# A change to a kernel

A Trainium2 kernel in raw Bass. Each change is traced through the code before it is run; then its result is given, and at the end why.

## The inputs

From the reference program:

~~~python
kernel_name = 'mk_lm_tower_d1_tok_ids768_r4_bb73b2'
~~~

The reference program's inputs, by name, type and shape:

~~~text
x: int32 [64, 128]
L0_tok_emb: float32 [50257, 192]
L0_attn_W_qkv: float32 [192, 4608]
L0_attn_b_qkv: float32 [4608]
L0_attn_W_proj: float32 [1536, 192]
L0_attn_b_proj: float32 [192]
L0_ffn_switch_w: float32 [192, 8]
L0_ffn_switch_b: float32 [8]
L0_ffn_w1: float32 [8, 192, 768]
L0_ffn_b1: float32 [8, 768]
L0_ffn_w2: float32 [8, 768, 192]
L0_ffn_b2: float32 [8, 192]
~~~

## The kernel

This version passes the check below. Parts that the changes do not touch are left out, as marked.

~~~python
from contextlib import ExitStack
import concourse.bass as bass
from concourse import mybir
ALU = mybir.AluOpType
ACT = mybir.ActivationFunctionType
AX = mybir.AxisListType
F32 = mybir.dt.float32
F16 = mybir.dt.float16
BF16 = mybir.dt.bfloat16
I32 = mybir.dt.int32
U16 = mybir.dt.uint16
U8 = mybir.dt.uint8
P = 128
B, T = 64, 128
N = B * T
D = 192
HEADS = 8
HD = HEADS * D
DH = D // 2
DT = D // 3
TQ = HD // P
GT = T // HEADS
G = N // GT
TG = G // P
CG = P // GT
UNIT = 2
CU = P // UNIT
CHUNKS = (G + 1 + CG - 1) // CG
E = 8
F = 768
FC = F // P
CAP = int(1.25 * N / E)
HALF = GT // 2
MS = 4
MU = MS * CG
FILLS = 8
EPS = 1e-5
NOWHERE = 65536.0
PAD = 65535
NCOL = 28
TILE = 32
SLOTS = 12 * TILE
SPARE = 3
GID, RANKZ, KIND = GT, GT + 1, GT + 2
FROM = GT + 4
BIG = FROM + GT
BYTES = BIG + 2
PAY = BYTES + 2 * T
def build(nc, x, emb, w_qkv, b_qkv, w_proj, b_proj, sw, sb_, w1, b1, w2, b2, out):
    ctx = ExitStack()
    with ctx:
        def sb(name, shape, dt=F32):
            return ctx.enter_context(nc.sbuf_tensor(name, shape, dt))
        def sem(name):
            return ctx.enter_context(nc.semaphore(name))
        bx_d = nc.dram_tensor("bx_d", (CHUNKS * P, 2 * D + 1), F32, kind="Internal").ap()
# ... lines 57 to 59 left out
        AREA = 2 * 3 * HD
        area = sb("area", [P, AREA])
        wqk_s = area[:, 0:3 * HD].rearrange("p (c n) -> p c n", c=3)
        wv_s = area[:, 3 * HD:9 * HD // 2].rearrange("p (c n) -> p c n", c=3)
        bv_s = area[:, 9 * HD // 2:11 * HD // 2]
        wproj_s = sb("wproj_s", [DH, 2 * HEADS, D])
        bproj_s = sb("bproj_s", [1, D])
        bqk_in = sb("bqk_in", [2 * TQ, P])
        bqk = sb("bqk", [P, 2, TQ])
# ... lines 69 to 72 left out
        WORK = 8192
        work = sb("work", [P, WORK])
        ident = sb("ident", [P, P])
        ident_h = sb("ident_h", [P, P], F16)
        ones = sb("ones", [P, P])
        ones_h = sb("ones_h", [P, P], F16)
# ... lines 79 to 83 left out
        lead_h = sb("lead_h", [P, P], F16)
        iota_ru = sb("iota_ru", [P, P], F16)
        iota_rb = sb("iota_rb", [P, P], F16)
# ... lines 87 to 93 left out
        row_i = sb("row_i", [P, 8], I32)
# ... lines 95 to 127 left out
        slot_i = sb("slot_i", [P, 1], I32)
        pay = sb("pay", [P, TG, PAY], F16)
# ... lines 130 to 140 left out
        mult = sb("mult", [P, 1])
# ... lines 142 to 154 left out
        xt = sb("xt", [P, 3, P])
# ... lines 156 to 169 left out
        mrow = sb("mrow", [P, P])
# ... lines 171 to 180 left out
        banks = [ctx.enter_context(nc.psum_tensor(f"bank{i}", [P, 512], F32)) for i in range(8)]
        mm = banks[0:4]
        PV_BANK = (1, 3, 0, 2)
        ps_s = banks[4:6]
        ps_t = banks[6]
        ps_m = banks[7]
        ps_y = ps_m[:, 0:D]
        ps_xt = ps_t[:, 0:3 * P]
        ps_bqk = ps_s[1][:, 0:2 * TQ]
# ... lines 190 to 204 left out
        RB = 8
        NB = B // RB
# ... lines 207 to 210 left out
        def cut(base, n):
            a = used[0]
            used[0] += n
            assert used[0] <= base.shape[1]
            return base[:, a:a + n]
# ... lines 216 to 222 left out
        q_hi = at_q[:, 0:HEADS * P].rearrange("p (g j r) -> p g j r", g=CG, j=HEADS)
# ... lines 224 to 227 left out
        VP = used[0]
# ... lines 229 to 231 left out
        ot = at_q[0:DH, :].rearrange("p (h j t) -> p h j t", h=2, j=HEADS)
# ... lines 233 to 268 left out
        s_bqkv_in = sem("s_bqkv_in")
        s_bqk_mm = sem("s_bqk_mm")
        s_bv_mm = sem("s_bv_mm")
        s_bv = sem("s_bv")
        s_bqk = sem("s_bqk")
# ... lines 274 to 288 left out
        s_moved = sem("s_moved")
# ... lines 290 to 297 left out
        s_xt = sem("s_xt")
# ... lines 299 to 321 left out
        s_fill_out = sem("s_fill_out")
# ... lines 323 to 329 left out
        s_extra = sem("s_extra")
# ... lines 331 to 355 left out
        s_yo_act = sem("s_yo_act")
        s_yo_dve = sem("s_yo_dve")
# ... lines 358 to 360 left out
        s_pool_steps = sem("s_pool_steps")
        block = ctx.enter_context(nc.Block())
        @block.sync
        def _(sp):
            sp.sem_inc(s_v_moved, 128)
            sp.sem_inc(s_bx_out, 16)
            sp.sem_inc(s_pt, 1)
            sp.sem_inc(s_cur_in, 16)
            sp.sem_inc(s_yo_act, 2)
            sp.sem_inc(s_yo_dve, 2)
            sp.dma_start(x_i[0:B, :], x).then_inc(s_x_in, 16)
            sp.dma_start(x_i[B:2 * B, :], x).then_inc(s_x_in, 16)
            for h in range(2):
                sp.dma_start(wv_s[DT * h:DT * (h + 1), :, :],
                             w_qkv[:, 2 * HD + h * HD // 2:2 * HD + (h + 1) * HD // 2].rearrange("(c p) n -> p c n", c=3)).then_inc(s_wqkv_in, 16)
            for h in range(2):
                sp.dma_start(wqk_s[DT * h:DT * (h + 1), :, :], w_qkv[:, h * HD:(h + 1) * HD].rearrange("(c p) n -> p c n", c=3)).then_inc(s_wqkv_in, 16)
            sp.wait_ge(s_moved, 16)
            sp.dma_start(w1_s[0:DH, 1, :, :], w1[:, DH:D, :].rearrange("e p f -> p e f")).then_inc(s_w1_in, 16)
            for h in range(2):
                sp.dma_start(w1_s[DH:DH + 1, h, :, :], b1.rearrange("(o e) f -> o e f", o=1)).then_inc(s_w1_in, 16)
            sp.dma_start(b2_s[:, :], b2).then_inc(s_w2_in, 16)
            sp.wait_ge(s_counts, 1)
            n = sp.value_load(counts_i[0:1, 0:1], min_val=1, max_val=CHUNKS)
            with sp.Fori(0, n) as c:
                for i in range(2):
                    sp.wait_ge(s_dve_tiles, c * 11 + 2 * i + 2)
                    sp.sem_inc(s_sp_steps, 1)
                    for j in (2 * i, 2 * i + 1, 2 * i + 4, 2 * i + 5):
                        sp.dma_start(bass.AP(work, VP + j * WORK, [[CG * WORK, GT], [D, CG], [1, D]]), vn[:, j * D:(j + 1) * D]).then_inc(s_v_moved, 16)
            for f in range(FC):
                sp.dma_start(w2_s[:, f, :, :], w2.rearrange("e (c p) d -> c p e d", p=P)[f]).then_inc(s_w2_in, 16)
            sp.wait_ge(s_bz, n)
            sp.sem_inc(s_sp_steps, 1)
            for i in range(FILLS):
                rows = N // FILLS
                sp.dma_start(out_rows[i * rows:(i + 1) * rows, :].rearrange("(p r) d -> p r d", p=P),
                             bz.rearrange("p (r d) -> p r d", r=1).to_broadcast([P, rows // P, D])).then_inc(s_fill_out, 16)
            sp.wait_ge(s_bx_out, n * 16 + 16)
            sp.sem_inc(s_sp_steps, 1)
            with sp.Fori(0, n) as j:
                sp.wait_ge(s_yo_mm, j * 4 + 4)
                sp.sem_inc(s_sp_steps, 1)
                sp.dma_start(bx[:, 0:2 * D + 1], bx_d[bass.ds(j * P, P), :]).then_inc(s_cur_in, 16)
            sp.wait_ge(s_cur_in, n * 16 + 16)
            sp.sem_inc(s_sp_steps, 1)
            sp.wait_ge(s_fill_out, 16 * FILLS)
            sp.nop()
        @block.gpsimd
        def _(pool):
            def iota(out_, pattern, base, mult_):
                return pool.iota(out_, pattern, base=base, channel_multiplier=mult_, allow_small_or_imprecise_dtypes=True)
            iota(row_i[:, 5:6], [[0, 1]], 0, 1)
            pool.memset(c128[:, :], 128.0)
            pool.memset(slot_i[:, :], int(NOWHERE))
            pool.drain().then_inc(s_rows_set, 1)
            iota(ibase[0:B, :], [[1, B]], 1, 0)
            iota(ibase[B:2 * B, :], [[1, B]], 1 + B, 0)
            pool.drain()
            pool.memset(reset_g[:, :, :], 1.0)
            pool.memset(ones_h[:, :], 1.0)
            pool.memset(ident_h[:, :], 0.0)
            pool.drain()
            pool.memset(reset_g[:, :, 0:1], 0.0)
            pool.affine_select(out=ident_h[:, :], in_=ident_h[:, :], compare_op=ALU.not_equal, fill=1.0, base=0,
                               pattern=[[-1, P]], channel_multiplier=1)
            pool.drain()
# ... lines 428 to 434 left out
            pool.tensor_copy(pay[:, :, GID], gid_h[:, :])
            pool.memset(pay[:, :, KIND + 1], 0.0)
            pool.memset(pay[:, :, BIG + 1], 0.0)
            iota(iota_ru[:, :], [[1, GT // UNIT], [0, UNIT], [GT // UNIT, CG]], 1, 0)
            iota(iota_rb[:, :], [[0, GT], [CG, CG]], 1, 0)
            iota(iota_1h[:, :], [[1, P]], 1, 0)
            iota(iota_c[:, :, :], [[0, 2], [1, T]], 1, 0)
            iota(iota_f[:, :], [[1, P]], 0, 0)
# ... lines 443 to 459 left out
            pool.memset(halfm[CU:P, :], -1.0)
            pool.drain()
            pool.memset(minus_half[:, :], -0.5)
            pool.memset(ones[:, :], 1.0)
            pool.memset(ident[:, :], 0.0)
            pool.memset(first[:, :], 0.0)
            pool.memset(lead_h[:, :], 0.0)
            pool.drain()
            pool.memset(xft[DH:DH + 1, 0, :], 1.0)
            pool.drain()
            pool.memset(m16[0:1, 0:1], float(GT))
            pool.memset(flags[:, 0:1], 1.0)
            pool.memset(first[0:1, :], 1.0)
            pool.affine_select(out=ident[:, :], in_=ident[:, :], compare_op=ALU.not_equal, fill=1.0, base=0,
                               pattern=[[-1, P]], channel_multiplier=1)
            for h in range(2):
                lead = lead_h[:, CU * h:CU * (h + 1)].rearrange("p (g k) -> p g k", g=CG)
                pool.affine_select(out=lead, in_=lead, compare_op=ALU.not_equal, fill=1.0, base=0,
                                   pattern=[[-1, CG], [-UNIT * CG, GT // UNIT]], channel_multiplier=1)
            pool.drain().then_inc(s_consts, 1)
            iota(iota_q8[:, :], [[MU, 2]], 0, 1)
            iota(slot_of[:, 0:1], [[0, 1]], 0, 1)
# ... lines 482 to 505 left out
            def deviation(s, count):
                pool.wait_ge(s_var, count)
                pool.sem_inc(s_pool_steps, 1)
                pool.tensor_scalar(s[:, 9:10], s[:, 7:8], EPS, None, ALU.add)
                pool.drain()
                pool.tensor_tensor(s[:, 8:9], s[:, 9:10], minus_half[:, :], ALU.pow).then_inc(s_dev, 1)
            pool.wait_ge(s_counts, 1)
            n = pool.value_load(counts_i[0:1, 0:1], min_val=1, max_val=CHUNKS)
            with pool.Fori(0, n) as c:
                pool.wait_ge(s_id, c + 1)
                pool.sem_inc(s_pool_steps, 1)
                pool.indirect_dma_start(emb_t[:, :], None, emb, bass.IndirectOffsetOnAxis(ap=idi[:, 0:1], axis=0)).then_inc(s_moved, 16)
                deviation(st, c * 2 + 1)
                deviation(st2, c * 2 + 2)
            def chunk_out():
                pool.indirect_dma_start(out_halves, bass.IndirectOffsetOnAxis(ap=slot_i[:, 0:1], axis=0), yo, None,
                                        bounds_check=2 * G - 1, oob_is_err=False).then_inc(s_moved, 16)
            pool.wait_ge(s_w2_in, 16 * (FC + 1))
            with pool.Fori(0, n) as j:
                pool.wait_ge(s_extra, j + 1)
                pool.sem_inc(s_pool_steps, 1)
                for t in range(SPARE):
                    e = pool.value_load(extra_i[0:1, t:t + 1], min_val=0, max_val=E - 1)
                    last = pool.tensor_copy(w2_x[:, t, :, :], w2_s[:, :, bass.ds(e, 1), :].rearrange("p f e d -> p f (e d)"))
                last.then_inc(s_w2_x, 1)
                pool.wait_ge(s_yo_act, j * 2 + 2)
                pool.sem_inc(s_pool_steps, 1)
                pool.wait_ge(s_yo_dve, j * 2 + 2)
                pool.sem_inc(s_pool_steps, 1)
                pool.wait_ge(s_fill_out, 16 * FILLS)
                chunk_out()
            pool.wait_ge(s_az, n)
            pool.sem_inc(s_pool_steps, 1)
            pool.tensor_copy(zt[:, :, :], az[:, :].rearrange("p (r d) -> p r d", r=1).to_broadcast([P, GT, D])).then_inc(s_zt, 1)
            pool.wait_ge(s_zt, 1)
            pool.wait_ge(s_zslot, n)
            pool.sem_inc(s_pool_steps, 1)
            pool.indirect_dma_start(out_groups, bass.IndirectOffsetOnAxis(ap=zslot_i[:, 0:1], axis=0),
                                    zt[:, :, :].rearrange("p r d -> p (r d)"), None,
                                    bounds_check=G - 1, oob_is_err=False).then_inc(s_z_out, 16)
            pool.indirect_dma_start(out_rows, bass.IndirectOffsetOnAxis(ap=bslot_i[0:GT, 0:1], axis=0),
                                    az[0:GT, :], None, bounds_check=N - 1, oob_is_err=False).then_inc(s_z_out, 16)
            pool.wait_ge(s_yo_act, n * 2 + 2)
            pool.sem_inc(s_pool_steps, 1)
            pool.wait_ge(s_yo_dve, n * 2 + 2)
            pool.sem_inc(s_pool_steps, 1)
            chunk_out()
            pool.wait_ge(s_moved, n * 32 + 16)
            pool.sem_inc(s_pool_steps, 1)
            pool.wait_ge(s_z_out, 32)
            pool.nop()
        @block.scalar
        def _(se):
            se.dma_start(bqk_in[:, :], b_qkv[0:2 * HD].rearrange("(t p) -> t p", p=P)).then_inc(s_bqkv_in, 16)
            se.dma_start(bv_s[0:1, :], b_qkv[2 * HD:3 * HD].rearrange("(o n) -> o n", o=1)).then_inc(s_bqkv_in, 16)
            se.dma_start(bproj_s[:, :], b_proj.rearrange("(o n) -> o n", o=1)).then_inc(s_small_in, 16)
            se.dma_start(wsw_s[0:DH, :, :], sw.rearrange("(h p) e -> p h e", h=2)).then_inc(s_small_in, 16)
# ... lines 563 to 570 left out
            last.then_inc(s_bytes, 1)
            se.wait_ge(s_bqk_mm, 1)
            se.copy(bqk[:, :, :].rearrange("p w t -> p (w t)"), ps_bqk).then_inc(s_bqk, 1)
            for i in range(4):
                se.wait_ge(s_bv_mm, i + 1)
                se.copy(bv_s[:, 384 * i:384 * (i + 1)], mm[i][:, 0:384]).then_inc(s_bv, 1)
            se.wait_ge(s_counts, 1)
            n = se.value_load(counts_i[0:1, 0:1], min_val=1, max_val=CHUNKS)
            with se.Fori(0, n) as c:
                se.wait_ge(s_rows_mm, c + 1)
                se.copy(rowp[:, :], ps_from).then_inc(s_rowp, 1)
                for w, dst in enumerate((q_lo, k_lo)):
                    se.wait_ge(s_tile_mm, c * 14 + 5 + w)
                    for m in range(4):
                        last = se.activation(dst[:, :, 2 * m, :], mm[2 * w][0:DT, P * m:P * (m + 1)].rearrange("p (r g) -> p g r", g=CG),
                                             ACT.Identity, bias=bqk[0:DT, w, 3 * m:3 * m + 1])
                    last.then_inc(s_act_tiles, 1)
                se.wait_ge(s_tile_mm, c * 14 + 9)
                for m in range(4):
                    last = se.activation(q_hi[:, :, 2 * m + 1, :], mm[0][:, P * m:P * (m + 1)].rearrange("p (r g) -> p g r", g=CG),
                                         ACT.Identity, bias=bqk[:, 0, 3 * m + 2:3 * m + 3])
                last.then_inc(s_act_tiles, 1)
                for half in range(2):
# ... lines 594 to 597 left out
                for half in range(2):
                    se.wait_ge(s_pt_mm, c * 2 + half + 1)
                    se.copy(pt[:, 4 * half:4 * half + 4, :].rearrange("p g a -> p (g a)"), ps_t[:, :]).then_inc(s_pt, 1)
                for i in range(2):
                    se.wait_ge(s_tile_mm, c * 14 + 11 + 2 * i)
                    se.copy(ot[:, 0, :, :].rearrange("p j (r g) -> p g j r", g=CG)[:, 4 * i:4 * i + 4],
                            mm[PV_BANK[2 * i]][0:DH, :].rearrange("p (g j r) -> p g j r", g=4, j=HEADS)).then_inc(s_act_tiles, 1)
                se.wait_ge(s_lmax, c + 1)
                se.activation(rt[:, 8:16], ps_l, ACT.Exp, bias=rt[:, 1:2], accum_out=rt[:, 2:3]).then_inc(s_lexp, 1)
# ... lines 607 to 609 left out
            def spare_first(t):
                e = se.value_load(extra_i[0:1, t:t + 1], min_val=0, max_val=E - 1)
                return se.copy(w1_x[:, t, :, :], w1_s[:, :, bass.ds(e, 1), :].rearrange("p h e f -> p h (e f)"))
            def gelu(j, g):
                for i in range(2):
                    se.wait_ge(s_h_mm, j * 6 + 2 * g + i + 1)
                    se.activation(hg[:, g % 2, 384 * i:384 * (i + 1)], mm[2 * (g % 2) + i][:, 0:384], ACT.Gelu).then_inc(s_hg, 1)
            def hidden_turned(j, g, parts):
                for i in range(parts):
                    se.wait_ge(s_ht_mm, j * 6 + 2 * g + i + 1)
                    se.copy(ht[:, 3 * i:3 * i + 3, :].rearrange("p f s -> p (f s)"), ps_s[i][:, 0:384]).then_inc(s_ht_act, 1)
            def out_stored(j, g):
                se.wait_ge(s_o_mm, j * 3 + g + 1)
                se.copy(o_sb[:, g, :], ps_o).then_inc(s_o_act, 1)
            se.wait_ge(s_w1_in, 64)
            with se.Fori(0, n) as j:
                se.activation(warm[:, :], ones[0:1, 0:1], ACT.Gelu)
                se.wait_ge(s_xs_mm, j + 1)
                se.copy(xs[0:DH, 0, :], ps_s[0][0:DH, 0:SLOTS]).then_inc(s_xs_act, 1)
                se.wait_ge(s_extra, j + 1)
                se.sem_inc(s_act_steps, 1)
                for t in range(SPARE - 1):
# ... lines 632 to 639 left out
                out_stored(j, 1)
                hidden_turned(j, 2, 1)
                out_stored(j, 2)
                se.wait_ge(s_moved, (n + j) * 16 + 16)
                for i in range(2):
                    se.wait_ge(s_yo_mm, j * 4 + 2 * i + 1)
                    se.copy(yo[:, 4 * i * D:(4 * i + 2) * D], mm[2 * i][:, 0:2 * D]).then_inc(s_yo_act, 1)
            se.nop()
        @block.tensor
        def _(pe):
            def over(a, m_, k_):
                return a.rearrange("p (a b) -> p a b", b=1).to_broadcast([P, m_, k_])
            pe.wait_ge(s_order, 1)
            pe.wait_ge(s_cls, 1)
            rank = ps_rank.rearrange("p (a t) -> p a t", a=3)
            for t in range(TG):
                pe.matmul(rank, before_h[:, :], cls[:, :, t:t + 1].to_broadcast([P, 3, TG]), start=t == 0, stop=False)
# ... lines 657 to 660 left out
            last.then_inc(s_rank_mm, 1)
            def turn_rows(src_, a, b):
                pe.transpose(a[0:DH, :], src_[:, 0:DH], ident[:, :])
                return pe.transpose(b[0:DH, :], src_[:, DH:D], ident[:, :])
            def run_idle(k):
                for i in range(k):
                    pe.matmul(ps_s[0][:, :], ones_h[:, :], pay[:, :, :].rearrange("p t k -> p (t k)")[:, 0:512], start=True, stop=True)
            pe.wait_ge(s_bytes, 1)
            pe.wait_ge(s_consts, 1)
            pe.wait_ge(s_counts, 1)
            n = pe.value_load(counts_i[0:1, 0:1], min_val=1, max_val=CHUNKS)
            pe.wait_ge(s_bqkv_in, 32)
            pe.transpose(ps_bqk, bqk_in[:, :], ident[0:2 * TQ, 0:2 * TQ]).then_inc(s_bqk_mm, 1)
            for i in range(4):
                pe.matmul(mm[i][:, 0:384], ones[0:1, :], bv_s[0:1, 384 * i:384 * (i + 1)], start=True, stop=True).then_inc(s_bv_mm, 1)
            with pe.Fori(0, n) as c:
                pe.wait_ge(s_pick, c + 1)
                for t in range(TG):
# ... lines 679 to 687 left out
                run_idle(17)
                pe.wait_ge(s_moved, c * 16 + 16)
                run_idle(10)
                pe.wait_ge(s_wqkv_in, 64)
                pe.wait_ge(s_xn, c + 1)
                for h in range(2):
                    for t in range(3):
                        last = pe.matmul(ps_xt[DT * h:DT * (h + 1), P * t:P * (t + 1)], xn[:, DT * t:DT * (t + 1)], ident[:, :], start=True, stop=True)
                last.then_inc(s_xt_mm, 1)
                pe.wait_ge(s_xt, c + 1)
                lower, upper = slice(0, DT), slice(DT, P)
                for i in range(2):
                    vs = slice(384 * i, 384 * (i + 1))
                    for t in range(3):
                        a_ = pe.matmul(mm[i][:, 0:384], xt[lower, t, :], wv_s[lower, t, vs], start=t == 0, stop=t == 2)
                        b_ = pe.matmul(mm[2 + i][:, 0:384], xt[upper, t, :], wv_s[upper, t, vs], start=t == 0, stop=t == 2)
                    a_.then_inc(s_tile_mm, 1)
                    b_.then_inc(s_tile_mm, 1)
                for y in range(3):
                    pe.wait_ge(s_dve_tiles, c * 11 + 2 * y + 2)
                    if y == 2:
                        pe.wait_ge(s_act_tiles, c * 5 + 2)
                    for m in range(4):
                        fs = slice(P * (3 * m + y), P * (3 * m + y + 1))
                        os = slice(P * m, P * (m + 1))
                        for t in range(3):
                            a_ = pe.matmul(mm[y % 2][:, os], wqk_s[lower, t, fs], xt[lower, t, :], start=t == 0, stop=t == 2)
                            b_ = pe.matmul(mm[2 + y % 2][:, os], wqk_s[upper, t, fs], xt[upper, t, :], start=t == 0, stop=t == 2)
                    a_.then_inc(s_tile_mm, 1)
                    b_.then_inc(s_tile_mm, 1)
                pe.wait_ge(s_mdiag, c + 1)
                pe.matmul(ps_t[:, 0:P], ones[:, :], mdiag[:, :], start=True, stop=True).then_inc(s_mrow_mm, 1)
                pe.wait_ge(s_act_tiles, c * 5 + 3)
                pe.wait_ge(s_dve_tiles, c * 11 + 9)
                pe.wait_ge(s_sides, c + 1)
                for half in range(2):
# ... lines 724 to 727 left out
                            last = pe.matmul(ps_s[half][:, P * (g % 4):P * (g % 4 + 1)], q_[:, g, :, :].rearrange("p j r -> p (j r)"),
                                             k_[:, P * g:P * (g + 1)], start=False, stop=h == 1, skip_group_check=True)
                    last.then_inc(s_s_mm, 1)
                pe.wait_ge(s_mrow, c + 1)
                for half in range(2):
                    pe.wait_ge(s_p, c * 2 + half + 1)
                    pe.wait_ge(s_pt, c * 2 + half + 1)
# ... lines 735 to 759 left out
                pe.matmul(ps_l, xft[:, 0, :], wsw_s[:, 0, :], start=True, stop=False)
                pe.matmul(ps_l, xft[0:DH, 1, :], wsw_s[0:DH, 1, :], start=False, stop=True).then_inc(s_l_mm, 1)
                run_idle(5)
                pe.wait_ge(s_route, c + 1)
                pe.matmul(ps_cum, lower_h[:, :], onehot[:, :], start=True, stop=True)
                pe.matmul(ps_cnt, ones_h[:, :], onehot[:, :], start=True, stop=True).then_inc(s_cnt_mm, 1)
                pe.wait_ge(s_bx, c + 1)
                pe.matmul(ps_z0, first[:, :], bx[:, :], start=True, stop=True).then_inc(s_z0_mm, 1)
                run_idle(8)
            pe.wait_ge(s_w1_in, 64)
            pe.wait_ge(s_w2_in, 16 * (FC + 1))
            def first_of(g, t, h, i):
                k_ = DH + h
                fs = slice(384 * i, 384 * (i + 1))
                return w1_s[0:k_, h, 4 * g + t, fs] if g < 2 else w1_x[0:k_, t, h, fs]
            def second_of(g, t, f):
                return w2_s[:, f, 4 * g + t, :] if g < 2 else w2_x[:, t, f, :]
            def tiles(g):
                return 4 if g < 2 else SPARE
            def hidden(g):
                for i in range(2):
                    bank = mm[2 * (g % 2) + i]
                    for h in range(2):
                        for t in range(tiles(g)):
                            a = P * g + TILE * t
                            last = pe.matmul(bank[TILE * t:TILE * (t + 1), 0:384], xs[0:DH + h, h, a:a + TILE], first_of(g, t, h, i),
                                             start=h == 0, stop=h == 1)
                    last.then_inc(s_h_mm, 1)
            def turn_hidden(j, g):
                for i in range(2):
                    pe.wait_ge(s_hg, j * 6 + 2 * g + i + 1)
                    for f in range(3):
                        last = pe.transpose(ps_s[i][:, P * f:P * (f + 1)], hg[:, g % 2, P * (3 * i + f):P * (3 * i + f + 1)], ident[:, :])
                    last.then_inc(s_ht_mm, 1)
            def expert_out(g):
                for f in range(FC):
                    for t in range(tiles(g)):
                        last = pe.matmul(ps_o[TILE * t:TILE * (t + 1), :], ht[:, f, TILE * t:TILE * (t + 1)], second_of(g, t, f),
                                         start=f == 0, stop=f == FC - 1)
                last.then_inc(s_o_mm, 1)
            def rows_out(i, lhs, rhs, opened):
                for a in range(2):
                    r = 2 * i + a
                    last = pe.matmul(mm[i][:, D * a:D * (a + 1)], lhs[:, 2 * r:2 * r + 2, :].rearrange("p h u -> p (h u)"), rhs,
                                     start=not opened and a == 0, stop=opened, skip_group_check=True)
                return last
            with pe.Fori(0, n) as j:
# ... lines 807 to 823 left out
                pe.matmul(ps_t[:, GT:GT + 1], ahead[:, :], ones_h[:, 0:1], start=True, stop=True)
                pe.matmul(ps_t[:, GT + 1:GT + 2], lead_h[:, :], v_h[:, :], start=True, stop=True).then_inc(s_ahead_mm, 1)
                pe.wait_ge(s_w1_x, j + 1)
                hidden(2)
# ... lines 828 to 843 left out
                pe.matmul(ps_c0, back[:, 0, 0:1].to_broadcast([P, P]), o_sb[:, 0, :], start=False, stop=False)
                pe.matmul(ps_c0, back[:, 1, 0:1].to_broadcast([P, P]), o_sb[:, 1, :], start=False, stop=True).then_inc(s_acc3_mm, 1)
                for i in range(2):
                    rows_out(i, sel_b, bm, False)
# ... lines 848 to 855 left out
                pe.wait_ge(s_o_act, j * 3 + 3)
                pe.matmul(ps_acc, back[:, 2, :], o_sb[:, 2, :], start=False, stop=True).then_inc(s_acc_mm, 1)
                pe.wait_ge(s_c, j + 1)
                pe.wait_ge(s_sel_k, j + 1)
                for i in range(4):
                    rows_out(i, sel_k, acc, True).then_inc(s_yo_mm, 1)
            pe.nop()
        @block.vector
        def _(dve):
            def then(ins):
                dve.drain()
            def over(a, dims):
                return a.to_broadcast([P] + dims)
            dve.memset(x_pad[:, :], PAD)
            dve.wait_ge(s_rows_set, 1)
            r0 = row_i[:, 0:1]
            dve.tensor_scalar(row_i[:, 6:7], row_i[:, 5:6], CG - 1, 4, ALU.bitwise_and, ALU.logical_shift_left)
            then(dve.tensor_scalar(row_i[:, 7:8], row_i[:, 5:6], 3, None, ALU.arith_shift_right))
            then(dve.tensor_tensor(r0, row_i[:, 6:7], row_i[:, 7:8], ALU.add))
            dve.tensor_scalar(row_i[:, 1:2], r0, 1, None, ALU.bitwise_and)
            dve.tensor_scalar(row_i[:, 2:3], r0, GT - 1, None, ALU.bitwise_and)
            dve.tensor_scalar(row_i[:, 3:4], r0, 1, None, ALU.arith_shift_right)
# ... lines 878 to 888 left out
            def blk(t, k):
                return t[:, offs[k]:offs[k + 1]].rearrange("p (r i) -> p r i", r=RB)
# ... lines 891 to 940 left out
            then(dve.tensor_scalar(tot_i[:, 0:1], tot[:, 1:2], ab[:, 2 * TG:2 * TG + 1], float(CU - CG), ALU.add, ALU.add))
            dve.tensor_scalar(counts_i[0:1, 0:1], tot_i[0:1, 0:1], 6, None, ALU.arith_shift_right).then_inc(s_counts, 1)
            dve.scalar_tensor_tensor(out=zr[:, :], in0=rank[:, 2, :], scalar=1.0, in1=clf[:, 2, :], op0=ALU.add, op1=ALU.mult)
            dve.tensor_scalar(mz[:, :], tot[:, 2:3], float(GT), None, ALU.mult)
            dve.drain()
            n = dve.value_load(counts_i[0:1, 0:1], min_val=1, max_val=CHUNKS)
            def norm(dst, src_, s, count):
                then(dve.bn_stats(s[:, 0:6], src_))
                dve.bn_aggr(s[:, 6:8], s[:, 0:6]).then_inc(s_var, 1)
                dve.wait_ge(s_dev, count)
                return dve.tensor_scalar(dst, src_, s[:, 6:7], s[:, 8:9], ALU.subtract, ALU.mult)
            def turned(dst):
                return dve.tensor_copy(dst[0:DH, :, :], ps_m[0:DH, D:D + 2 * P].rearrange("p (h t) -> p h t", h=2))
            lower, upper = slice(0, DT), slice(DT, P)
            def biased(dst, src_, b_):
                k_ = src_.shape[0]
                return dve.tensor_tensor(dst.rearrange("p g j r -> p j g r"), src_.rearrange("p (j r g) -> p j g r", j=4, g=CG),
                                         b_.rearrange("p (j o u) -> p j o u", o=1, u=1).to_broadcast([k_, 4, CG, GT]), ALU.add)
            dve.wait_ge(s_bqk, 1)
            dve.wait_ge(s_consts, 1)
            with dve.Fori(0, n) as c:
# ... lines 962 to 989 left out
                then(dve.tensor_scalar(mult[:, :], cur[:, 3:4], m16[:, bass.ds(c, 1)], None, ALU.add))
                dve.tensor_scalar(mdiag[:, :], ident[:, :], mult[:, :], None, ALU.mult).then_inc(s_mdiag, 1)
                dve.wait_ge(s_mask, 1)
                then(dve.tensor_scalar(nbq[:, :], iota_q8[:, :], q8r[:, :], None, ALU.is_lt))
# ... lines 994 to 997 left out
                dve.tensor_copy(zl_row[:, :], ps_zrow)
                dve.wait_ge(s_moved, c * 16 + 16)
                then(dve.tensor_scalar(h_cur[:, :], emb_t[:, :], match[:, :], None, ALU.mult))
                norm(xn[:, :], h_cur[:, :], st, c * 2 + 1).then_inc(s_xn, 1)
                dve.wait_ge(s_xt_mm, c + 1)
                dve.tensor_copy(xt[:, :, :].rearrange("p t a -> p (t a)"), ps_xt).then_inc(s_xt, 1)
                dve.wait_ge(s_bv, 4)
                dve.wait_ge(s_v_moved, c * 128 + 128)
                for k, i in enumerate((0, 2, 1, 3)):
                    dve.wait_ge(s_tile_mm, c * 14 + k + 1)
                    vs = slice(384 * i, 384 * (i + 1))
                    dve.tensor_tensor(vn[:, vs], mm[i][:, 0:384], bv_s[:, vs], ALU.add).then_inc(s_dve_tiles, 1)
                for w, dst in enumerate((q_hi, k_hi)):
                    dve.wait_ge(s_tile_mm, c * 14 + 5 + w)
                    biased(dst[lower, :, 0:HEADS:2, :], mm[2 * w][upper, :], bqk[upper, w, 0:TQ:3]).then_inc(s_dve_tiles, 1)
                for w, (hi, lo) in enumerate(((q_hi, q_lo), (k_hi, k_lo))):
                    dve.wait_ge(s_tile_mm, c * 14 + 7 + w)
                    biased(hi[upper, :, 0:HEADS:2, :], mm[2 * w + 1][lower, :], bqk[lower, w, 1:TQ:3])
                    biased(lo[:, :, 1:HEADS:2, :], mm[2 * w + 1][upper, :], bqk[upper, w, 1:TQ:3]).then_inc(s_dve_tiles, 1)
                dve.wait_ge(s_tile_mm, c * 14 + 10)
                biased(k_hi[:, :, 1:HEADS:2, :], mm[2][:, :], bqk[:, 1, 2:TQ:3]).then_inc(s_dve_tiles, 1)
                dve.wait_ge(s_mrow_mm, c + 1)
                dve.tensor_copy(mrow[:, :], ps_t[:, 0:P]).then_inc(s_mrow, 1)
                for half in range(2):
                    gs = slice(4 * half, 4 * half + 4)
                    dve.wait_ge(s_s_mm, c * 2 + half + 1)
                    then(dve.tensor_reduce(sm[:, 0, gs], ps_s[half][:, :].rearrange("p (g l) -> p g l", g=4), AX.X, ALU.max))
                    dve.tensor_scalar(sm[:, 1, gs], sm[:, 0, gs], -1.0, None, ALU.mult).then_inc(s_max, 1)
                for half in range(2):
                    gs = slice(4 * half, 4 * half + 4)
                    dve.wait_ge(s_exp, c * 2 + half + 1)
                    exg = ex[:, gs, :].rearrange("p g (k j) -> p g k j", j=HEADS)
                    then(dve.tensor_tensor(exg, exg, over(mrow[:, :].rearrange("p (k g o) -> p g k o", g=CG, o=1)[:, gs], [4, GT, HEADS]), ALU.mult))
                    then(dve.tensor_reduce(sm[:, 2, gs], ex[:, gs, :], AX.X, ALU.add))
                    then(dve.tensor_scalar(sm[:, 3, gs], sm[:, 2, gs], 1e-30, float(D) ** 0.5, ALU.max, ALU.mult))
                    then(dve.reciprocal(sm[:, 3, gs], sm[:, 3, gs]))
                    dve.tensor_tensor(ex[:, gs, :], ex[:, gs, :], over(sm[:, 3, gs].rearrange("p (g o) -> p g o", o=1), [4, P]), ALU.mult).then_inc(s_p, 1)
                for i in range(2):
                    dve.wait_ge(s_tile_mm, c * 14 + 12 + 2 * i)
                    dve.tensor_copy(ot[:, 1, :, :].rearrange("p j (r g) -> p g j r", g=CG)[:, 4 * i:4 * i + 4],
                                    mm[PV_BANK[2 * i + 1]][0:DH, :].rearrange("p (g j r) -> p g j r", g=4, j=HEADS)).then_inc(s_dve_tiles, 1)
                dve.wait_ge(s_y_mm, c + 1)
                then(dve.tensor_tensor(h1[:, :], h_cur[:, :], ps_y, ALU.add))
# ... lines 1041 to 1083 left out
            def paired(a):
                return a.rearrange("p (r h) -> p h r", h=2)
            def halves(a):
                return a.rearrange("p (h r) -> p h r", h=2)
            with dve.Fori(0, n) as j:
                dve.tensor_scalar(extra_i[:, :], cur[0:1, 25:25 + SPARE], float(E - 1), None, ALU.min).then_inc(s_extra, 1)
                dve.tensor_copy(v_h, lead)
                dve.tensor_copy(paired(z_out), halves(zrow))
# ... lines 1092 to 1094 left out
                dve.wait_ge(s_xs_mm, j + 1)
                dve.tensor_copy(xs[:, 1, :], ps_s[1][0:DH + 1, 0:SLOTS]).then_inc(s_xs_dve, 1)
                dve.wait_ge(s_turn_mm, j + 1)
                dve.tensor_scalar(turned_e, rb[0:E, :], pcol[0:E, :], None, ALU.is_equal).then_inc(s_onehot, 1)
# ... lines 1099 to 1146 left out
                dve.wait_ge(s_ht_mm, j * 6 + 6)
                dve.tensor_copy(ht[:, 3:6, :].rearrange("p f s -> p (f s)"), ps_s[1][:, 0:384]).then_inc(s_ht_dve, 1)
                dve.wait_ge(s_acc3_mm, j + 1)
                then(dve.scalar_tensor_tensor(out=dz[:, :], in0=ps_c0, scalar=p0, in1=xp0[:, :], op0=ALU.mult, op1=ALU.subtract))
# ... lines 1151 to 1173 left out
                dve.drain()
                dve.wait_ge(s_acc_mm, j + 1)
                dve.scalar_tensor_tensor(out=acc, in0=ps_acc, scalar=prob, in1=xp, op0=ALU.mult, op1=ALU.subtract).then_inc(s_c, 1)
                dve.wait_ge(s_moved, (n + j) * 16 + 16)
                dve.tensor_copy(slot_i[:, :], sc[:, 20:21])
                for i in range(2):
                    dve.wait_ge(s_yo_mm, j * 4 + 2 * i + 2)
                    dve.tensor_copy(yo[:, (4 * i + 2) * D:(4 * i + 4) * D], mm[2 * i + 1][:, 0:2 * D]).then_inc(s_yo_dve, 1)
                then(dve.tensor_copy(cur[:, :], cols[:, bass.ds(j + 1, 1), :].rearrange("p o k -> p (o k)")))
                dve.tensor_scalar(perm[:, :], iota_s[:, :], cur[:, 24:25], None, ALU.is_equal).then_inc(s_perm, 1)
                dve.sem_inc(s_cur, 1)
            dve.nop()
_INS = ["x", "L0_tok_emb", "L0_attn_W_qkv", "L0_attn_b_qkv", "L0_attn_W_proj", "L0_attn_b_proj",
        "L0_ffn_switch_w", "L0_ffn_switch_b", "L0_ffn_w1", "L0_ffn_b1", "L0_ffn_w2", "L0_ffn_b2"]
def kernel(**inputs):
# ... lines 1189 to 1193 left out
    for name in _INS:
        a = _np.ascontiguousarray(inputs[name])
        arrays[f"in_{name}"] = a
        args.append(nc.dram_tensor(f"in_{name}", a.shape, mybir.dt.from_np(a.dtype), kind="ExternalInput").ap())
    args.append(nc.dram_tensor("out_0", (B, T, D), F32, kind="ExternalOutput").ap())
# ... lines 1199 to 1202 left out
~~~

## The check

Each version is built for the chip and then run in the instruction-level simulator with its race detector on. The run must end, and the outputs must be finite and agree with the reference within bounds. A version can fail by a data race, a semaphore race, a deadlock, NaN or inf, wrong values, a read of memory that it has not written, or a refusal by the build. The simulator fills memory that was never written with NaN and refuses most reads of bytes that still belong to an earlier tile. The race detector takes semaphore waits and drains, with what follows from them, as order. Queue order serves between TensorE's matmuls and transposes, except in the row-tile case below; on another engine it does not order a compute instruction's write after an earlier compute instruction's read, whatever the distance. It also counts as data races, when nothing orders them, two engines on one PSUM bank and 32-partition quadrant, reads included; two matmuls from different row tiles of one tiling mode into one bank and quadrant; and two Pool instructions in which different Q7 cores both read or both write the same 16 partitions, the cores being counted from each operand's start partition. A wait on an engine's compute instruction covers its earlier compute instructions. Most reads of SBUF or PSUM bytes last written under another tensor's name are refused, padding included.

## Change 1, to the kernel above

~~~diff
--- before.py
+++ after.py
@@ -62,6 +62,8 @@
         wqk_s = area[:, 0:3 * HD].rearrange("p (c n) -> p c n", c=3)
         wv_s = area[:, 3 * HD:9 * HD // 2].rearrange("p (c n) -> p c n", c=3)
         bv_s = area[:, 9 * HD // 2:11 * HD // 2]
+        XT_R = 11 * HD // 2
+        xt_r = area[:, XT_R:XT_R + 3 * P].rearrange("p (t a) -> p t a", t=3)
         wproj_s = sb("wproj_s", [DH, 2 * HEADS, D])
         bproj_s = sb("bproj_s", [1, D])
         bqk_in = sb("bqk_in", [2 * TQ, P])
@@ -410,9 +412,8 @@
         def _(pool):
             def iota(out_, pattern, base, mult_):
                 return pool.iota(out_, pattern, base=base, channel_multiplier=mult_, allow_small_or_imprecise_dtypes=True)
-            iota(row_i[:, 5:6], [[0, 1]], 0, 1)
+            iota(row_i[:, 0:1], [[0, 1]], 0, 1)
             pool.memset(c128[:, :], 128.0)
-            pool.memset(slot_i[:, :], int(NOWHERE))
             pool.drain().then_inc(s_rows_set, 1)
             iota(ibase[0:B, :], [[1, B]], 1, 0)
             iota(ibase[B:2 * B, :], [[1, B]], 1 + B, 0)
@@ -420,7 +421,11 @@
             pool.memset(reset_g[:, :, :], 1.0)
             pool.memset(ones_h[:, :], 1.0)
             pool.memset(ident_h[:, :], 0.0)
-            pool.drain()
+            pool.memset(ident[:, :], 0.0)
+            pool.memset(ones[:, :], 1.0)
+            pool.drain()
+            pool.affine_select(out=ident[:, :], in_=ident[:, :], compare_op=ALU.not_equal, fill=1.0, base=0,
+                               pattern=[[-1, P]], channel_multiplier=1)
             pool.memset(reset_g[:, :, 0:1], 0.0)
             pool.affine_select(out=ident_h[:, :], in_=ident_h[:, :], compare_op=ALU.not_equal, fill=1.0, base=0,
                                pattern=[[-1, P]], channel_multiplier=1)
@@ -435,8 +440,8 @@
             pool.tensor_copy(pay[:, :, GID], gid_h[:, :])
             pool.memset(pay[:, :, KIND + 1], 0.0)
             pool.memset(pay[:, :, BIG + 1], 0.0)
-            iota(iota_ru[:, :], [[1, GT // UNIT], [0, UNIT], [GT // UNIT, CG]], 1, 0)
-            iota(iota_rb[:, :], [[0, GT], [CG, CG]], 1, 0)
+            iota(iota_ru[:, :], [[1, CU], [0, UNIT]], 1, 0)
+            iota(iota_rb[:, :], [[CG, CG], [0, GT]], 1, 0)
             iota(iota_1h[:, :], [[1, P]], 1, 0)
             iota(iota_c[:, :, :], [[0, 2], [1, T]], 1, 0)
             iota(iota_f[:, :], [[1, P]], 0, 0)
@@ -460,8 +465,6 @@
             pool.memset(halfm[CU:P, :], -1.0)
             pool.drain()
             pool.memset(minus_half[:, :], -0.5)
-            pool.memset(ones[:, :], 1.0)
-            pool.memset(ident[:, :], 0.0)
             pool.memset(first[:, :], 0.0)
             pool.memset(lead_h[:, :], 0.0)
             pool.drain()
@@ -470,12 +473,8 @@
             pool.memset(m16[0:1, 0:1], float(GT))
             pool.memset(flags[:, 0:1], 1.0)
             pool.memset(first[0:1, :], 1.0)
-            pool.affine_select(out=ident[:, :], in_=ident[:, :], compare_op=ALU.not_equal, fill=1.0, base=0,
-                               pattern=[[-1, P]], channel_multiplier=1)
-            for h in range(2):
-                lead = lead_h[:, CU * h:CU * (h + 1)].rearrange("p (g k) -> p g k", g=CG)
-                pool.affine_select(out=lead, in_=lead, compare_op=ALU.not_equal, fill=1.0, base=0,
-                                   pattern=[[-1, CG], [-UNIT * CG, GT // UNIT]], channel_multiplier=1)
+            pool.affine_select(out=lead_h[:, :].rearrange("p (h u) -> p h u", h=2), in_=lead_h[:, :].rearrange("p (h u) -> p h u", h=2),
+                               compare_op=ALU.not_equal, fill=1.0, base=0, pattern=[[0, 2], [-UNIT, CU]], channel_multiplier=1)
             pool.drain().then_inc(s_consts, 1)
             iota(iota_q8[:, :], [[MU, 2]], 0, 1)
             iota(slot_of[:, 0:1], [[0, 1]], 0, 1)
@@ -521,23 +520,28 @@
                 pool.indirect_dma_start(out_halves, bass.IndirectOffsetOnAxis(ap=slot_i[:, 0:1], axis=0), yo, None,
                                         bounds_check=2 * G - 1, oob_is_err=False).then_inc(s_moved, 16)
             pool.wait_ge(s_w2_in, 16 * (FC + 1))
-            with pool.Fori(0, n) as j:
-                pool.wait_ge(s_extra, j + 1)
-                pool.sem_inc(s_pool_steps, 1)
+            def spares():
                 for t in range(SPARE):
                     e = pool.value_load(extra_i[0:1, t:t + 1], min_val=0, max_val=E - 1)
                     last = pool.tensor_copy(w2_x[:, t, :, :], w2_s[:, :, bass.ds(e, 1), :].rearrange("p f e d -> p f (e d)"))
                 last.then_inc(s_w2_x, 1)
-                pool.wait_ge(s_yo_act, j * 2 + 2)
+            pool.wait_ge(s_extra, 1)
+            spares()
+            with pool.Fori(0, n - 1) as j:
+                pool.wait_ge(s_fill_out, 16 * FILLS)
+                pool.wait_ge(s_yo_act, j * 2 + 4)
                 pool.sem_inc(s_pool_steps, 1)
-                pool.wait_ge(s_yo_dve, j * 2 + 2)
+                pool.wait_ge(s_yo_dve, j * 2 + 4)
                 pool.sem_inc(s_pool_steps, 1)
-                pool.wait_ge(s_fill_out, 16 * FILLS)
                 chunk_out()
+                pool.wait_ge(s_extra, j + 2)
+                pool.sem_inc(s_pool_steps, 1)
+                spares()
             pool.wait_ge(s_az, n)
             pool.sem_inc(s_pool_steps, 1)
             pool.tensor_copy(zt[:, :, :], az[:, :].rearrange("p (r d) -> p r d", r=1).to_broadcast([P, GT, D])).then_inc(s_zt, 1)
             pool.wait_ge(s_zt, 1)
+            pool.wait_ge(s_fill_out, 16 * FILLS)
             pool.wait_ge(s_zslot, n)
             pool.sem_inc(s_pool_steps, 1)
             pool.indirect_dma_start(out_groups, bass.IndirectOffsetOnAxis(ap=zslot_i[:, 0:1], axis=0),
@@ -550,7 +554,7 @@
             pool.wait_ge(s_yo_dve, n * 2 + 2)
             pool.sem_inc(s_pool_steps, 1)
             chunk_out()
-            pool.wait_ge(s_moved, n * 32 + 16)
+            pool.wait_ge(s_moved, n * 32)
             pool.sem_inc(s_pool_steps, 1)
             pool.wait_ge(s_z_out, 32)
             pool.nop()
@@ -582,12 +586,12 @@
                 for w, dst in enumerate((q_lo, k_lo)):
                     se.wait_ge(s_tile_mm, c * 14 + 5 + w)
                     for m in range(4):
-                        last = se.activation(dst[:, :, 2 * m, :], mm[2 * w][0:DT, P * m:P * (m + 1)].rearrange("p (r g) -> p g r", g=CG),
+                        last = se.activation(dst[:, :, 2 * m, :], mm[2 * w][0:DT, P * m:P * (m + 1)].rearrange("p (g r) -> p g r", g=CG),
                                              ACT.Identity, bias=bqk[0:DT, w, 3 * m:3 * m + 1])
                     last.then_inc(s_act_tiles, 1)
                 se.wait_ge(s_tile_mm, c * 14 + 9)
                 for m in range(4):
-                    last = se.activation(q_hi[:, :, 2 * m + 1, :], mm[0][:, P * m:P * (m + 1)].rearrange("p (r g) -> p g r", g=CG),
+                    last = se.activation(q_hi[:, :, 2 * m + 1, :], mm[0][:, P * m:P * (m + 1)].rearrange("p (g r) -> p g r", g=CG),
                                          ACT.Identity, bias=bqk[:, 0, 3 * m + 2:3 * m + 3])
                 last.then_inc(s_act_tiles, 1)
                 for half in range(2):
@@ -600,7 +604,7 @@
                     se.copy(pt[:, 4 * half:4 * half + 4, :].rearrange("p g a -> p (g a)"), ps_t[:, :]).then_inc(s_pt, 1)
                 for i in range(2):
                     se.wait_ge(s_tile_mm, c * 14 + 11 + 2 * i)
-                    se.copy(ot[:, 0, :, :].rearrange("p j (r g) -> p g j r", g=CG)[:, 4 * i:4 * i + 4],
+                    se.copy(ot[:, 0, :, 64 * i:64 * i + 64].rearrange("p j (g r) -> p g j r", r=GT),
                             mm[PV_BANK[2 * i]][0:DH, :].rearrange("p (g j r) -> p g j r", g=4, j=HEADS)).then_inc(s_act_tiles, 1)
                 se.wait_ge(s_lmax, c + 1)
                 se.activation(rt[:, 8:16], ps_l, ACT.Exp, bias=rt[:, 1:2], accum_out=rt[:, 2:3]).then_inc(s_lexp, 1)
@@ -640,7 +644,7 @@
                 out_stored(j, 1)
                 hidden_turned(j, 2, 1)
                 out_stored(j, 2)
-                se.wait_ge(s_moved, (n + j) * 16 + 16)
+                se.wait_ge(s_moved, (n + j) * 16)
                 for i in range(2):
                     se.wait_ge(s_yo_mm, j * 4 + 2 * i + 1)
                     se.copy(yo[:, 4 * i * D:(4 * i + 2) * D], mm[2 * i][:, 0:2 * D]).then_inc(s_yo_act, 1)
@@ -650,6 +654,10 @@
             def over(a, m_, k_):
                 return a.rearrange("p (a b) -> p a b", b=1).to_broadcast([P, m_, k_])
             pe.wait_ge(s_order, 1)
+            pe.wait_ge(s_bqkv_in, 32)
+            pe.transpose(ps_bqk, bqk_in[:, :], ident[0:2 * TQ, 0:2 * TQ]).then_inc(s_bqk_mm, 1)
+            for i in range(4):
+                pe.matmul(mm[i][:, 0:384], ones[0:1, :], bv_s[0:1, 384 * i:384 * (i + 1)], start=True, stop=True).then_inc(s_bv_mm, 1)
             pe.wait_ge(s_cls, 1)
             rank = ps_rank.rearrange("p (a t) -> p a t", a=3)
             for t in range(TG):
@@ -662,17 +670,15 @@
             def turn_rows(src_, a, b):
                 pe.transpose(a[0:DH, :], src_[:, 0:DH], ident[:, :])
                 return pe.transpose(b[0:DH, :], src_[:, DH:D], ident[:, :])
-            def run_idle(k):
+            def run_idle(k, bank=mm[3]):
                 for i in range(k):
-                    pe.matmul(ps_s[0][:, :], ones_h[:, :], pay[:, :, :].rearrange("p t k -> p (t k)")[:, 0:512], start=True, stop=True)
+                    pe.matmul(bank[:, :], ones_h[:, :], pay[:, :, :].rearrange("p t k -> p (t k)")[:, 0:512], start=True, stop=True)
             pe.wait_ge(s_bytes, 1)
             pe.wait_ge(s_consts, 1)
+            pe.wait_ge(s_bqk, 1)
+            pe.wait_ge(s_bv, 4)
             pe.wait_ge(s_counts, 1)
             n = pe.value_load(counts_i[0:1, 0:1], min_val=1, max_val=CHUNKS)
-            pe.wait_ge(s_bqkv_in, 32)
-            pe.transpose(ps_bqk, bqk_in[:, :], ident[0:2 * TQ, 0:2 * TQ]).then_inc(s_bqk_mm, 1)
-            for i in range(4):
-                pe.matmul(mm[i][:, 0:384], ones[0:1, :], bv_s[0:1, 384 * i:384 * (i + 1)], start=True, stop=True).then_inc(s_bv_mm, 1)
             with pe.Fori(0, n) as c:
                 pe.wait_ge(s_pick, c + 1)
                 for t in range(TG):
@@ -694,15 +700,16 @@
                     for t in range(3):
                         last = pe.matmul(ps_xt[DT * h:DT * (h + 1), P * t:P * (t + 1)], xn[:, DT * t:DT * (t + 1)], ident[:, :], start=True, stop=True)
                 last.then_inc(s_xt_mm, 1)
-                pe.wait_ge(s_xt, c + 1)
+                pe.wait_ge(s_xt, c * 2 + 1)
                 lower, upper = slice(0, DT), slice(DT, P)
                 for i in range(2):
                     vs = slice(384 * i, 384 * (i + 1))
                     for t in range(3):
-                        a_ = pe.matmul(mm[i][:, 0:384], xt[lower, t, :], wv_s[lower, t, vs], start=t == 0, stop=t == 2)
-                        b_ = pe.matmul(mm[2 + i][:, 0:384], xt[upper, t, :], wv_s[upper, t, vs], start=t == 0, stop=t == 2)
+                        a_ = pe.matmul(mm[i][:, 0:384], xt_r[lower, t, :], wv_s[lower, t, vs], start=t == 0, stop=t == 2)
+                        b_ = pe.matmul(mm[2 + i][:, 0:384], xt_r[upper, t, :], wv_s[upper, t, vs], start=t == 0, stop=t == 2)
                     a_.then_inc(s_tile_mm, 1)
                     b_.then_inc(s_tile_mm, 1)
+                pe.wait_ge(s_xt, c * 2 + 2)
                 for y in range(3):
                     pe.wait_ge(s_dve_tiles, c * 11 + 2 * y + 2)
                     if y == 2:
@@ -717,6 +724,7 @@
                     b_.then_inc(s_tile_mm, 1)
                 pe.wait_ge(s_mdiag, c + 1)
                 pe.matmul(ps_t[:, 0:P], ones[:, :], mdiag[:, :], start=True, stop=True).then_inc(s_mrow_mm, 1)
+                run_idle(8, ps_m)
                 pe.wait_ge(s_act_tiles, c * 5 + 3)
                 pe.wait_ge(s_dve_tiles, c * 11 + 9)
                 pe.wait_ge(s_sides, c + 1)
@@ -728,6 +736,7 @@
                             last = pe.matmul(ps_s[half][:, P * (g % 4):P * (g % 4 + 1)], q_[:, g, :, :].rearrange("p j r -> p (j r)"),
                                              k_[:, P * g:P * (g + 1)], start=False, stop=h == 1, skip_group_check=True)
                     last.then_inc(s_s_mm, 1)
+                run_idle(20)
                 pe.wait_ge(s_mrow, c + 1)
                 for half in range(2):
                     pe.wait_ge(s_p, c * 2 + half + 1)
@@ -869,9 +878,6 @@
             dve.memset(x_pad[:, :], PAD)
             dve.wait_ge(s_rows_set, 1)
             r0 = row_i[:, 0:1]
-            dve.tensor_scalar(row_i[:, 6:7], row_i[:, 5:6], CG - 1, 4, ALU.bitwise_and, ALU.logical_shift_left)
-            then(dve.tensor_scalar(row_i[:, 7:8], row_i[:, 5:6], 3, None, ALU.arith_shift_right))
-            then(dve.tensor_tensor(r0, row_i[:, 6:7], row_i[:, 7:8], ALU.add))
             dve.tensor_scalar(row_i[:, 1:2], r0, 1, None, ALU.bitwise_and)
             dve.tensor_scalar(row_i[:, 2:3], r0, GT - 1, None, ALU.bitwise_and)
             dve.tensor_scalar(row_i[:, 3:4], r0, 1, None, ALU.arith_shift_right)
@@ -954,7 +960,7 @@
             lower, upper = slice(0, DT), slice(DT, P)
             def biased(dst, src_, b_):
                 k_ = src_.shape[0]
-                return dve.tensor_tensor(dst.rearrange("p g j r -> p j g r"), src_.rearrange("p (j r g) -> p j g r", j=4, g=CG),
+                return dve.tensor_tensor(dst.rearrange("p g j r -> p j g r"), src_.rearrange("p (j g r) -> p j g r", j=4, g=CG),
                                          b_.rearrange("p (j o u) -> p j o u", o=1, u=1).to_broadcast([k_, 4, CG, GT]), ALU.add)
             dve.wait_ge(s_bqk, 1)
             dve.wait_ge(s_consts, 1)
@@ -1000,6 +1006,7 @@
                 then(dve.tensor_scalar(h_cur[:, :], emb_t[:, :], match[:, :], None, ALU.mult))
                 norm(xn[:, :], h_cur[:, :], st, c * 2 + 1).then_inc(s_xn, 1)
                 dve.wait_ge(s_xt_mm, c + 1)
+                dve.tensor_copy(xt_r.rearrange("p t (r g) -> p t g r", g=CG), ps_xt.rearrange("p (t g r) -> p t g r", t=3, g=CG)).then_inc(s_xt, 1)
                 dve.tensor_copy(xt[:, :, :].rearrange("p t a -> p (t a)"), ps_xt).then_inc(s_xt, 1)
                 dve.wait_ge(s_bv, 4)
                 dve.wait_ge(s_v_moved, c * 128 + 128)
@@ -1027,14 +1034,14 @@
                     gs = slice(4 * half, 4 * half + 4)
                     dve.wait_ge(s_exp, c * 2 + half + 1)
                     exg = ex[:, gs, :].rearrange("p g (k j) -> p g k j", j=HEADS)
-                    then(dve.tensor_tensor(exg, exg, over(mrow[:, :].rearrange("p (k g o) -> p g k o", g=CG, o=1)[:, gs], [4, GT, HEADS]), ALU.mult))
+                    then(dve.tensor_tensor(exg, exg, over(mrow[:, :].rearrange("p (g k o) -> p g k o", g=CG, o=1)[:, gs], [4, GT, HEADS]), ALU.mult))
                     then(dve.tensor_reduce(sm[:, 2, gs], ex[:, gs, :], AX.X, ALU.add))
                     then(dve.tensor_scalar(sm[:, 3, gs], sm[:, 2, gs], 1e-30, float(D) ** 0.5, ALU.max, ALU.mult))
                     then(dve.reciprocal(sm[:, 3, gs], sm[:, 3, gs]))
                     dve.tensor_tensor(ex[:, gs, :], ex[:, gs, :], over(sm[:, 3, gs].rearrange("p (g o) -> p g o", o=1), [4, P]), ALU.mult).then_inc(s_p, 1)
                 for i in range(2):
                     dve.wait_ge(s_tile_mm, c * 14 + 12 + 2 * i)
-                    dve.tensor_copy(ot[:, 1, :, :].rearrange("p j (r g) -> p g j r", g=CG)[:, 4 * i:4 * i + 4],
+                    dve.tensor_copy(ot[:, 1, :, 64 * i:64 * i + 64].rearrange("p j (g r) -> p g j r", r=GT),
                                     mm[PV_BANK[2 * i + 1]][0:DH, :].rearrange("p (g j r) -> p g j r", g=4, j=HEADS)).then_inc(s_dve_tiles, 1)
                 dve.wait_ge(s_y_mm, c + 1)
                 then(dve.tensor_tensor(h1[:, :], h_cur[:, :], ps_y, ALU.add))
@@ -1174,7 +1181,7 @@
                 dve.drain()
                 dve.wait_ge(s_acc_mm, j + 1)
                 dve.scalar_tensor_tensor(out=acc, in0=ps_acc, scalar=prob, in1=xp, op0=ALU.mult, op1=ALU.subtract).then_inc(s_c, 1)
-                dve.wait_ge(s_moved, (n + j) * 16 + 16)
+                dve.wait_ge(s_moved, (n + j) * 16)
                 dve.tensor_copy(slot_i[:, :], sc[:, 20:21])
                 for i in range(2):
                     dve.wait_ge(s_yo_mm, j * 4 + 2 * i + 2)
~~~

### Trace

1. The diff in order.
 - `xt_r` is a new view of `area`, columns 8448 on.
 - Pool setup: `row_i[:,0:1]` is written directly, the `slot_i` memset goes, and `ident`/`ones` are built earlier.
 - `iota_ru`, `iota_rb` and `lead_h` get new patterns.
 - Pool output loop: `n - 1` trips, with `spares()` hoisted; waits on `s_yo_act`, `s_yo_dve`, `s_extra`, `s_fill_out` and `s_moved` change.
 - ACT: Q/K and `ot` views, and the `s_moved` threshold.
 - PE: bias matmuls move ahead of the rank matmuls; `run_idle` goes to `mm[3]` or `ps_m`; V reads `xt_r`; `s_xt` counts two per trip.
 - DVE: `r0` arithmetic is removed; `biased`, `mrow` and `ot` views change; an `xt_r` copy is added; the `s_moved` threshold changes.

2. Space for `xt_r`. HD = 1536, so `bv_s` is area[6912:8448] and `xt_r` is [8448:8832]; AREA = 9216. It fits and overlaps none of the three printed weight views. Any other user of the area's tail would be in left-out lines.

3. Row order. GT = 16, CG = 8. The old partition was p = r*8+g with logical row `(p & 7) << 4` + `p >> 3` = 16g+r. Now `r0` = p, so p = 16g+r.
 - `iota_ru`: the old value at (a,b,g) is 1+a+8g, the unit of row 16g+2a+b. The new `[[1, CU], [0, UNIT]]` gives 1+p//2, which is the same unit.
 - `iota_rb`: 1+8g in both, now g-major.
 - `lead_h`: the old column 8g+k has its one at p = 16k+g, which is row 2k of group g. The new condition p-2u = 0 with u = 8g+k gives p = 16g+2k, the same row.
 All three translate exactly.

4. Do the attention views follow? Q and K multiply `xt`, still a straight copy of `ps_xt`, so their columns are (g r). ACT uses `"p (g r) -> p g r"` and `biased` uses `"p (j g r) -> p j g r"`, into unchanged destinations. `mrow` has one column per token row, so `(g k o)` sliced by `gs` is right. `ot[..., 64*i:64*i+64]` holds groups 4i to 4i+3 of 16 rows each, agreeing with the PSUM source (g j r).

5. V is the exception: the DMA's destination `[[CG*WORK, GT], [D, CG], [1, D]]` consumes source partitions as r*8+g. The new copy writes `xt_r` `(r g)` from `ps_xt` `(g r)`, and V takes `xt_r` as stationary. V's output partitions are therefore r*8+g, matching the DMA. The token permutation stays consistent.

6. `s_xt`: DVE increments after `xt_r`, then after `xt`. At c = 0 PE waits for 1 and 2; at c = 1 for 3 and 4; at n-1 for 2n-1 and 2n. Could the next trip overwrite `xt_r` during V? DVE waits for `s_tile_mm` through all V and Q/K matmuls before leaving the trip. `ps_t` is next written by the mrow matmul, after PE waited for `s_dve_tiles` c*11+6, which covers both earlier copies.

7. Pool output loop. The SP seeds `s_yo_act` and `s_yo_dve` with 2. For n = 3: gathers take `s_moved` to 48. At j = 0 ACT and DVE wait for 48 and write yo, giving 4 on each; Pool trip 0 waits for 4, issues chunk 0, and `s_moved` reaches 64. At j = 1 they wait for 64 and produce 6; Pool trip 1 waits for 6 and reaches 80. At j = 2 they wait for 80 and produce 8 = 2n+2; the final `chunk_out()` gives 96 = n*32. Each overwrite of yo or `slot_i` follows the preceding DMA's full count.

8. Does removing the `slot_i` memset expose uninitialised bytes? The first chunk store follows `s_yo_dve` 4, whose DVE instructions follow `dve.tensor_copy(slot_i[:, :], sc[:, 20:21])`. A wait on an engine's compute instruction covers its earlier compute instructions, so `slot_i` is ready.

9. Is reaching 4 ambiguous between SP's seeds and the compute increments? The value needs all of them, and further increments need chunk 0's store, issued after Pool's wait. No semaphore race follows.

10. Spares. Chunk 0's are copied after `s_extra` 1. Trip j copies chunk j+1's after `s_extra` j+2; the last trip j = n-2 needs n. DVE sends that increment after iteration j+1 begins, which does not need chunk j stored, so no cycle forms. DVE's earlier `s_yo_mm` wait covers PE's reading of the old `w2_x`. With n = 1 the loop has zero trips and the outside copy plus final store suffice. The new `s_fill_out` wait before the z stores covers that case too.

11. Early bias matmuls need `ident` and `ones`. Pool now builds them before or beside `ident_h`, with a drain between memset and select, and a later drain. PE waits for `s_order` first, whose increment is in left-out lines. PSUM: the bias results lie in `mm[0..3]` and `ps_s[1]`; ACT now reads them while PE goes on to `ps_rank`, whose bank is also left out. Before `run_idle`, the new `s_bqk` 1 and `s_bv` 4 waits close the printed banks. The `ps_rank` alias stays unverified.

12. `run_idle` on `mm[3]`. The 20 after the score matmuls: PE had waited for `s_dve_tiles` c*11+9, so the last Q/K reader of `mm[3]`, `biased` on `mm[2*w+1]`, is done; PV then follows on PE, which the Trainium skill says writes PSUM in issue order. V and PV restart the bank later. For the end-of-trip runs, projection needs `ot`, hence the `mm[3]` reader is finished by then, though its wait is in left-out lines.

13. `run_idle(8, ps_m)`: does a reader remain? Last trip's `ps_y` and `turned` reads are earlier DVE instructions than the `s_dve_tiles` c*11+6 already awaited; earlier ACT instructions are covered by `s_act_tiles` c*5+2. `ps_y` is formed later. The moving operand has 4*294 = 1176 columns, so `[0:512]` is in range and fills one bank.

14. Weighing: permutation, thresholds and lifetimes all agree on the printed lines. The riskiest new access is the store of yo with an uninitialised-at-start `slot_i`, closed by `s_yo_dve` `j * 2 + 4`. The remaining doubt is the unprinted PSUM aliases around the early bias matmuls and `mm[3]` idles. The forecast is a pass.

Verdict before the run: it passes the check (chance of passing: 76 in 100).

### Result

The version deadlocked.

~~~text
DeadlockException: Deadlock detected!
simulate(): machine quiescent with 5 timeline(s) still parked — deadlock:
  The program has branches, so an instruction said to be still to come may never run.
  Core 0: PL is stuck at I-359 (EventSemaphore, just before kernel.py:525): s_extra (Sem164) is 1 and must be >= 2. Everything found on this core that adds to it has run; DVE I-1632 (TensorScalarPtr, kernel.py:1096) is the last in program order.
  Core 0: DVE is stuck at I-1803 (EventSemaphore): barrier_Pool_Activation_PE_DVE_SP_release (Sem97) is 0 and must be >= 1. PL I-1808 (EventSemaphore) would add 4, but comes 36 instructions after I-359, where PL is stuck.
  Core 0: PE is stuck at I-1801 (EventSemaphore): barrier_Pool_Activation_PE_DVE_SP_release (Sem97) is 0 and must be >= 1. PL I-1808 (EventSemaphore) would add 4, but comes 36 instructions after I-359, where PL is stuck.
  Core 0: SP is stuck at I-1805 (EventSemaphore): barrier_Pool_Activation_PE_DVE_SP_release (Sem97) is 0 and must be >= 1. PL I-1808 (EventSemaphore) would add 4, but comes 36 instructions after I-359, where PL is stuck.
  Core 0: ACT is stuck at I-1799 (EventSemaphore): barrier_Pool_Activation_PE_DVE_SP_release (Sem97) is 0 and must be >= 1. PL I-1808 (EventSemaphore) would add 4, but comes 36 instructions after I-359, where PL is stuck.
~~~

## Trying a fix

Pool (PL) waits for `s_extra` 2 while it is 1. DVE, PE, SP and ACT are at the closing barrier, which only Pool would release. DVE adds one to `s_extra` per trip of `Fori(0, n)`, so n was 1. Pool is in `with pool.Fori(0, n - 1) as j:` at j = 0: `s_yo_act` and `s_yo_dve` had reached 4 = 2n+2, its early store was issued, and `pool.wait_ge(s_extra, j + 2)` has no sender. So `Fori(0, n - 1)` with n = 1 still runs its body once; the changed loop bound set the fault off. A repair can give Pool a count of at least 1, with n spare copies and n stores. Folding the leading spares and trailing store into n trips does this without the old dummy store. No other printed `Fori` has an n - 1 bound.

~~~diff
--- before.py
+++ after.py
@@ -526,7 +526,8 @@
                     last = pool.tensor_copy(w2_x[:, t, :, :], w2_s[:, :, bass.ds(e, 1), :].rearrange("p f e d -> p f (e d)"))
                 last.then_inc(s_w2_x, 1)
-            pool.wait_ge(s_extra, 1)
-            spares()
-            with pool.Fori(0, n - 1) as j:
+            with pool.Fori(0, n) as j:
+                pool.wait_ge(s_extra, j + 1)
+                pool.sem_inc(s_pool_steps, 1)
+                spares()
                 pool.wait_ge(s_fill_out, 16 * FILLS)
                 pool.wait_ge(s_yo_act, j * 2 + 4)
@@ -535,7 +536,4 @@
                 pool.sem_inc(s_pool_steps, 1)
                 chunk_out()
-                pool.wait_ge(s_extra, j + 2)
-                pool.sem_inc(s_pool_steps, 1)
-                spares()
             pool.wait_ge(s_az, n)
             pool.sem_inc(s_pool_steps, 1)
@@ -550,9 +548,4 @@
             pool.indirect_dma_start(out_rows, bass.IndirectOffsetOnAxis(ap=bslot_i[0:GT, 0:1], axis=0),
                                     az[0:GT, :], None, bounds_check=N - 1, oob_is_err=False).then_inc(s_z_out, 16)
-            pool.wait_ge(s_yo_act, n * 2 + 2)
-            pool.sem_inc(s_pool_steps, 1)
-            pool.wait_ge(s_yo_dve, n * 2 + 2)
-            pool.sem_inc(s_pool_steps, 1)
-            chunk_out()
             pool.wait_ge(s_moved, n * 32)
             pool.sem_inc(s_pool_steps, 1)
~~~

With n = 1 Pool waits for `s_extra` 1, copies the spares, waits for 4 and 4, and stores once, so `s_moved` ends at 32. For larger n the last trip needs `s_extra` n and 2n+2, which are sent. The z stores now follow the last chunk store; they were never ordered against chunk stores by a completion wait, so they should be disjoint. The remaining risk is a second fault behind the deadlock, in unprinted PSUM aliases or values. Chance of passing: 85 in 100.

The patched version passed the check.

The run confirms that n trips cure the deadlock for these inputs; the patched version was not run on a chip. The n stores without the leading one remain. Given up are the peeled spares and the z stores ahead of the last `yo` waits. "they were never ordered against chunk stores by a completion wait" guesses at left-out lines: the print shows it only for the last chunk's store, while the senders of `s_az` and `s_zslot` are unprinted.

## Why change 1 failed

The deciding rule is read from the message: this dynamic loop runs its body once even when its bounds are equal. It rests on `s_extra` having one increment per DVE trip, and on Pool standing inside a loop whose count was then 0.

Before the change, Pool's loop ran to `n`, and `min_val=1` declares that count above 0. Its trip j waited for `s_extra` j + 1, which DVE's trips up to j supply, and for 2j + 2 on the two `yo` semaphores, which the seeds and the trips before j supply.

A chip executing that body would hang too, as no increment remains; not run. The Trainium skill's page on hangs lists unsatisfiable semaphore waits as a cause.

The trace in hindsight. Step 10 failed: "With n = 1 the loop has zero trips and the outside copy plus final store suffice." It assumed a top-tested loop, the one property on which the rewrite depended, and closed on it without support. Step 7 ran only n = 3, so the store arithmetic was not tried at the smallest count.

The printed code gave the warning. `min_val=1` on the load of `counts_i` permits n = 1, and hence a bound of 0. Every other printed dynamic loop runs to `n`, so none had shown that an empty range is skipped. That n was 1 for these inputs is not printed above the result, but the code allowed it.

Step 7's count holds in the failing version for n of 2 or more only; steps 8 and 9 hold for n = 1 too. Step 14's claim that the thresholds all agree is false at n = 1. There the forced trip 0 has issued the only chunk's store, and step 7's closing store is not reached, since Pool stops at the `s_extra` wait in the same trip. Step 1's "`n - 1` trips" is false at n = 1 for the same reason. In the patched version each trip issues its own chunk's store, and step 7's thresholds hold from n = 1 on.

To carry over. When a peeled dynamic loop gets a bound such as `n - 1` and `n` may be 1, check that the loop really skips an empty range, and otherwise trace one forced trip against every wait in its body.
